# A change to a kernel

A Trainium2 kernel in raw Bass for eight cores. Each change is traced through the code before it is run; then its result is given, and at the end why.

## The inputs

From the reference program:

~~~python
kernel_name = 'mk_seq_postln_d1_jaxref_2048_3a6ed0'
~~~

The reference program's inputs, by name, type and shape, before any split over the cores:

~~~text
L0_attn_x: float32 [4, 2048, 2048]
L0_attn_Wq: float32 [2048, 2048]
L0_attn_Wk: float32 [2048, 2048]
L0_attn_Wv: float32 [2048, 2048]
L0_attn_Wo: float32 [2048, 2048]
L0_ffn_shared_w1: float32 [2, 2048, 1408]
L0_ffn_shared_b1: float32 [2, 1408]
L0_ffn_shared_w2: float32 [2, 1408, 2048]
L0_ffn_shared_b2: float32 [2, 2048]
L0_ffn_routed_w1: float32 [16, 2048, 1408]
L0_ffn_routed_b1: float32 [16, 1408]
L0_ffn_routed_w2: float32 [16, 1408, 2048]
L0_ffn_routed_b2: float32 [16, 2048]
L0_ffn_centroids: float32 [16, 2048]
L0_ffn_bias: float32 [16]
~~~

## The kernel

This version passes the check below. Parts that the changes do not touch are left out, as marked.

~~~python
import contextlib
import numpy as np
import ml_dtypes
import concourse.bass as bass
import concourse.mybir as mybir
from concourse.bass_utils import run_bass_kernel_spmd
F32 = mybir.dt.float32
BF16 = mybir.dt.bfloat16
I32 = mybir.dt.int32
U32 = mybir.dt.uint32
AF = mybir.ActivationFunctionType
ALU = mybir.AluOpType
AX = mybir.AxisListType
D = 2048
S = 2048
T = 1024
NT = 8
NH = 16
DH = 128
NF = 1408
FCH = 11
NR = 16
NE = 18
KR = 4
CAP = 320
LCAP = 384
INV = 0.08838834764831845
EPS = 1e-5
NEG = -1.0e30
EMPTY = 20000.0
NSLOT = 9
PRE_ATTN = 6
ENGINES = ("sync", "gpsimd", "tensor", "vector", "scalar")
SHARED = [(s, fc) for s in range(2) for fc in range(FCH)]
GROUPS = [SHARED[0:4], SHARED[4:8], SHARED[8:10], SHARED[10:12], SHARED[12:14],
          SHARED[14:16], SHARED[16:18], SHARED[18:22]]
FILL_AT = {0: 72, 3: 128, 5: 128, 7: 128, 9: 128, 11: 128}
TURN_AT = {(0, 4): 0, (0, 9): 1, (1, 4): 5}
PRE_EXPERTS = (0, 2, 4, 6, 8, 10, 12)
def pre_units():
    units = [("w1", s, fc) for s, fc in GROUPS[1]] + [("w2", s, fc) for s, fc in GROUPS[1]]
    for e in PRE_EXPERTS:
        units += [("w1", 2 + e, u) for u in range(FCH)] + [("w2", 2 + e, u) for u in range(FCH)]
    return units
PRE_UNITS = pre_units()
PRE_INDEX = {u: i for i, u in enumerate(PRE_UNITS)}
class SB:
    DMA_POOLS = {
# ... lines 49 to 54 left out
    def __init__(self):
        self.ops = {e: [] for e in ENGINES}
        self.cnt = {}
        self.pool_pos = {k: 0 for k in self.DMA_POOLS}
        self.emitted_wait = {}
    def branch_off(self):
        child = SB()
        child.cnt = dict(self.cnt)
        child.pool_pos = dict(self.pool_pos)
        child.emitted_wait = dict(self.emitted_wait)
        return child
    def dma(self, eng, fn, pool=None):
        pool = pool or eng
        sems = self.DMA_POOLS[pool]
        sem = sems[self.pool_pos[pool] % len(sems)]
        self.pool_pos[pool] += 1
        self.wait(eng, sem)
        self.do(eng, fn, sem, 16)
        return (sem, self.cnt[sem])
    def dma_total_marks(self, pool):
        return [(s, self.cnt.get(s, 0)) for s in self.DMA_POOLS[pool]]
    def wait_all(self, eng, marks):
        for s, v in marks:
            self.wait(eng, s, v)
    def do(self, eng, fn, sem=None, n=1):
        if sem is not None:
            self.cnt[sem] = self.cnt.get(sem, 0) + n
        self.ops[eng].append(("op", fn, sem, n))
    def wait(self, eng, sem, val=None):
        v = self.cnt.get(sem, 0) if val is None else val
        if v > 0 and self.emitted_wait.get((eng, sem), 0) < v:
            self.emitted_wait[(eng, sem)] = v
            self.ops[eng].append(("wait", sem, v))
    def mark(self, sem):
        return self.cnt.get(sem, 0)
    def vec(self, fn):
        self.do("vector", fn, "dv", 1)
        return ("dv", self.cnt["dv"])
    def vchain(self, fn):
        self.wait("vector", "dv")
        return self.vec(fn)
    def act(self, fn):
        self.do("scalar", fn, "ac", 1)
        return ("ac", self.cnt["ac"])
    def mm(self, fn, last):
        self.do("tensor", fn, "pe" if last else None, 1)
        return ("pe", self.cnt.get("pe", 0))
def kcount(i):
    return 256 * (i + 1)
def build_nc():
    nc = bass.Bass("TRN2", target_bir_lowering=False)
    xT = nc.dram_tensor("xT", [4 * 128, 16 * 512], F32, kind="ExternalInput").ap()
    xo = nc.dram_tensor("xo", [128, NT * D], F32, kind="ExternalInput").ap()
    wqkv = nc.dram_tensor("wqkv", [8 * 128, 3 * 4096], F32, kind="ExternalInput").ap()
    wo = nc.dram_tensor("wo", [128, 16 * D], F32, kind="ExternalInput").ap()
    w1x = nc.dram_tensor("w1x", [NE * 128, FCH * D], F32, kind="ExternalInput").ap()
    w2x = nc.dram_tensor("w2x", [NE * 128, FCH * D], F32, kind="ExternalInput").ap()
    b1x = nc.dram_tensor("b1x", [128, NE * FCH], F32, kind="ExternalInput").ap()
    b2x = nc.dram_tensor("b2x", [NE, D], F32, kind="ExternalInput").ap()
    cen = nc.dram_tensor("cen", [128, 16 * 16], F32, kind="ExternalInput").ap()
    m256 = nc.dram_tensor("m256", [128, 256], F32, kind="ExternalInput").ap()
    cbx = nc.dram_tensor("cbx", [128, 768], BF16, kind="ExternalInput").ap()
    cfx = nc.dram_tensor("cfx", [128, 192], F32, kind="ExternalInput").ap()
    out = nc.dram_tensor("out", [T, D], F32, kind="ExternalOutput").ap()
    u_scr = nc.dram_tensor("u_scr", [T, D], BF16).ap()
    y_scr = nc.dram_tensor("y_scr", [T * KR, D], F32).ap()
    list_scr = nc.dram_tensor("list_scr", [NR * LCAP, 1], F32).ap()
    wpre = nc.dram_tensor("wpre", [len(PRE_UNITS) * 128, D], BF16).ap()
    y_half = y_scr.rearrange("t (q c) -> (t q) c", q=2)
    y_quart = y_scr.rearrange("t (q c) -> (t q) c", q=4)
    ACOLS = 102400
    est = contextlib.ExitStack()
    def small(name, cols, dt):
        return est.enter_context(nc.sbuf_tensor(name, [128, cols], dt))
    ar = small("ar", ACOLS, BF16)
    cb_sb = small("cb_sb", 768, BF16)
    cf_sb = small("cf_sb", 192, F32)
    mask_sb = small("mask_sb", 256, BF16)
    cen_sb = small("cen_sb", 256, BF16)
    b1_sb = small("b1_sb", NE * FCH, F32)
    st_sb = small("st_sb", 16, F32)
    ln_sb = small("ln_sb", 64, F32)
    fill_sb = small("fill_sb", 48, F32)
    z_sb = small("z_sb", 128, F32)
    gk_sb = small("gk_sb", 32, F32)
    dest_sb = small("dest_sb", 32, U32)
    gidx_sb = small("gidx_sb", 48, U32)
    sidx_sb = small("sidx_sb", 96, U32)
    flag_sb = small("flag_sb", 8, I32)
    PP = est.enter_context(nc.psum_tensor("PP", [128, 4096], F32))
    ident_sb = cb_sb[:, 0:128]
    tri_sb = cb_sb[:, 128:256]
    ones_sb = cb_sb[:, 256:384]
    lower_sb = cb_sb[:, 384:640]
    zero_sb = cb_sb[:, 640:768]
    identf_sb = cf_sb[:, 0:128]
    ebase_sb = cf_sb[:, 128:144]
    bias_sb = cf_sb[:, 144:160]
    rid_sb = cf_sb[:, 160:192]
    negmx_sp = [st_sb[:, i:i + 1] for i in range(3)]
    lsum_sp = [st_sb[:, 3 + i:4 + i] for i in range(3)]
    linv_sp = [st_sb[:, 6 + i:7 + i] for i in range(3)]
    def carve(off, cols, dt=BF16):
        assert off + cols <= ACOLS
        v = ar[:, off:off + cols]
        return v.bitcast(dt) if dt != BF16 else v
    def psum_bank(b):
        return PP[:, b * 512:(b + 1) * 512]
    x_bf = carve(0, 32768)
# ... lines 164 to 181 left out
    G_bf = carve(80896, 1024)[0:NE, :]
    y_in = carve(98304, 4096, F32)
    def Hr(fc):
        return carve(29696 + fc * CAP, CAP) if fc < 9 else carve(79872 + (fc - 9) * CAP, CAP)
    big = [carve(69632, 2048), carve(71680, 2048)]
    tmp = [carve(73728 + 256 * i, 256, F32) for i in range(12)]
    sel_bf = carve(76800, 128)
    g_sb = carve(77056, 256, F32)
    def emit(plans):
        sb = SB()
        pre_mark = {}
        def precast(n):
            for unit in PRE_UNITS[len(pre_mark):len(pre_mark) + n]:
                kind, ge, u = unit
                k = PRE_INDEX[unit]
                src = w1x if kind == "w1" else w2x
                pre_mark[unit] = sb.dma("gpsimd", (lambda e, k=k, ge=ge, u=u, src=src: e.dma_start(
                    out=wpre[k * 128:(k + 1) * 128, :],
                    in_=src[ge * 128:(ge + 1) * 128, u * 2048:(u + 1) * 2048])), pool="pre")
# ... lines 201 to 204 left out
            sb.dma("gpsimd", lambda e: e.dma_start(out=cen_sb[:, :], in_=cen)),
            sb.dma("gpsimd", lambda e: e.dma_start(out=mask_sb[:, :], in_=m256)),
        ]
        sb.vec(lambda e: e.memset(fill_sb[:, :], EMPTY))
        sb.wait("sync", "dv")
        fill_mark = sb.dma("sync", lambda e: e.dma_start(out=list_scr.rearrange("(p j) c -> p (j c)", p=128),
                                                         in_=fill_sb[:, :]))
        def load_w(kind, g):
            c0 = "qkv".index(kind) * 4096
            return sb.dma("gpsimd", lambda e: e.dma_start(
                out=w_at[kind][:, :], in_=wqkv[g * 128:(g + 1) * 128, c0:c0 + 4096]))
        def load_x(c, hf):
            return sb.dma("gpsimd", lambda e: e.dma_start(
                out=x_bf[:, c * 8192 + hf * 4096: c * 8192 + (hf + 1) * 4096],
                in_=xT[c * 128:(c + 1) * 128, hf * 4096:(hf + 1) * 4096]))
# ... lines 220 to 231 left out
        BK_P = (4, 5)
        BK_T, BK_V = 6, 7
# ... lines 234 to 330 left out
        def next_w(kind, g):
            if g < 8:
                sb.wait("gpsimd", "pe", w_done[kind])
                w_ready[kind, g] = load_w(kind, g)
                precast(PRE_ATTN)
        for _ in proj_group(0):
            pass
        for kind in "qkv":
# ... lines 339 to 346 left out
        def fill(n):
            nonlocal fill_debt, fill_gen
            fill_debt += n
            while fill_debt > 0 and fill_gen is not None:
                got = next(fill_gen, None)
                if got is None:
                    fill_gen = None
                    break
                fill_debt -= got
            if fill_gen is None:
                fill_debt = 0.0
# ... lines 358 to 442 left out
        FILL_A, FILL_B, FILL_D = 3, 4, 4
# ... lines 444 to 477 left out
        for dn in range(4):
            wo_marks.append(sb.dma("gpsimd", (lambda e, dn=dn: e.dma_start(
                out=wo_sb[:, dn * 8192:(dn + 1) * 8192], in_=wo[:, dn * 8192:(dn + 1) * 8192]))))
        precast(len(PRE_UNITS))
        attn_pe = sb.mark("pe")
        attn_dv = sb.mark("dv")
        attn_ac = sb.mark("ac")
        order = [4, 5, 6, 0, 1, 2, 3, 7]
        xtm_ready = {}
        for ti in order:
            sb.wait("sync", "pe", proj_pe if ti in (4, 5, 6) else attn_pe)
            if ti not in (4, 5, 6):
                sb.wait("sync", "dv", attn_dv)
                sb.wait("sync", "ac", attn_ac)
            xtm_ready[ti] = sb.dma("sync", (lambda e, ti=ti: e.dma_start(
                out=x_tm[ti], in_=xo[:, ti * 2048:(ti + 1) * 2048])))
# ... lines 494 to 498 left out
        tp_free = {6: ("ac", attn_ac), 7: ("ac", ctx_evac_ac)}
        xhat_ready = {}
        gate_done = {}
        def ln_stats(ti, chunk):
            st = ln_sb[:, (ti % 2) * 32:(ti % 2) * 32 + 24]
            return sb.vchain(lambda e: e.bn_stats(st[:, chunk * 6:(chunk + 1) * 6],
                                                  x_tm[ti][:, chunk * 512:(chunk + 1) * 512]))
# ... lines 506 to 551 left out
        u_stored = []
        x2_ready = []
        def u_transpose(n, ti):
            par = n % 2
            sb.wait("tensor", *u_ready[ti])
            for half in range(2):
                bank = 6 + half
                sb.wait("tensor", *tp_free[bank])
                tb = psum_bank(bank).bitcast(BF16)
                for b in range(8):
                    dc = half * 8 + b
                    m = sb.mm((lambda e, b=b, dc=dc, tb=tb: e.transpose(
                        tb[:, b * 128:(b + 1) * 128], u_bf[par][:, dc * 128:(dc + 1) * 128], ident_sb)), b == 7)
                if half == 1:
                    u_freed[par] = u_freed[par] + [m]
                sb.wait("vector", *m)
                tp_free[bank] = sb.vec((lambda e, half=half, tb=tb: e.tensor_copy(
                    xhat3[:, half * 8:(half + 1) * 8, ti * 128:(ti + 1) * 128],
                    tb.rearrange("p (b t) -> p b t", b=8))))
            xhat_ready[ti] = tp_free[7]
        def gate_scores(ti):
            sb.wait("tensor", *xhat_ready[ti])
            for dc in range(16):
                m = sb.mm((lambda e, dc=dc: e.matmul(
                    PP[:, 5 * 512 + ti * 16: 5 * 512 + (ti + 1) * 16],
                    xhat[:, dc * 1024 + ti * 128: dc * 1024 + (ti + 1) * 128],
                    cen_sb[:, dc * 16:(dc + 1) * 16],
                    start=(dc == 0), stop=(dc == 15), skip_group_check=True)), dc == 15)
            gate_done[ti] = m
        sb.wait("tensor", "dv", attn_dv)
        for n, ti in enumerate(order):
# ... lines 583 to 589 left out
        ring = {"free": [], "plan": [], "at": {}, "load": {}, "used": [], "spare": None}
# ... lines 591 to 610 left out
        def pump():
            while ring["plan"] and ring["free"]:
                unit = ring["plan"].pop(0)
                slot, mark = ring["free"].pop(0)
                ring["at"][unit] = slot
                ring["load"][unit] = load_unit(unit, slot, mark)
            if not ring["plan"] and ring["spare"] is not None:
                ring["spare"] += ring["free"]
                ring["free"] = []
        def use(unit):
            if unit not in ring["used"]:
                ring["used"].append(unit)
            if plans is None:
                return ring_sb[0]
            sb.wait("tensor", *ring["load"][unit])
            return ring_sb[ring["at"][unit]]
        def release(unit, mark):
            if plans is None:
                return
            ring["free"].append((ring["at"].pop(unit), mark))
            pump()
        def set_plan(units):
            ring["plan"] = list(units)
            ring["used"] = []
            pump()
        rb = {}
        def take_bank():
            bank = next(iter(rb))
            sb.wait_all("tensor", rb.pop(bank))
            return bank
        def give_bank(bank, mark):
            rb[bank] = [mark]
        hs_free = [None]
        def w2_kind(ge):
            return "w2" if ge < 2 else "w2d"
        def dense_group(fcs, gate=None, bias2=False, after_tile=None, nt_outer=False):
            h_ready = {}
            pairs = [(j, nt) for j in range(len(fcs)) for nt in range(2)]
            if nt_outer:
                pairs = [(j, nt) for nt in range(2) for j in range(len(fcs))]
            for j, nt in pairs:
                ge, fc = fcs[j]
                bank = None
                for dc in range(16):
                    yield 1
                    if bank is None:
                        w = use(("w1", ge, fc))
                        bank = take_bank()
                        for ti in range(4 * nt, 4 * nt + 4):
                            sb.wait("tensor", *xhat_ready[ti])
                    m = sb.mm((lambda e, dc=dc, w=w, bank=bank, nt=nt: e.matmul(
                        psum_bank(bank), w[:, dc * 128:(dc + 1) * 128],
                        xhat[:, dc * 1024 + nt * 512: dc * 1024 + (nt + 1) * 512],
                        start=(dc == 0), stop=(dc == 15), skip_group_check=True)), dc == 15)
                sb.wait("scalar", *m)
                if hs_free[0] is not None:
                    sb.wait("scalar", *hs_free[0])
                h_ready[j] = sb.act((lambda e, j=j, nt=nt, bank=bank, c=ge * FCH + fc: e.activation(
                    Hs[j][:, nt * 512:(nt + 1) * 512], psum_bank(bank), AF.Relu, bias=b1_sb[:, c:c + 1])))
                give_bank(bank, h_ready[j])
                if nt == 1:
                    release(("w1", ge, fc), m)
            for ti in range(8):
                for dn in range(4):
                    bank = None
                    for j, (ge, fc) in enumerate(fcs):
                        yield 1
                        if bank is None:
                            bank = take_bank()
                        w = use((w2_kind(ge), ge, fc))
                        sb.wait("tensor", *h_ready[j])
                        last = j == len(fcs) - 1 and not bias2
                        m = sb.mm((lambda e, j=j, w=w, bank=bank, ti=ti, dn=dn, last=last: e.matmul(
                            psum_bank(bank), Hs[j][:, ti * 128:(ti + 1) * 128], w[:, dn * 512:(dn + 1) * 512],
                            start=(j == 0), stop=last, skip_group_check=True)), last)
                    if bias2:
                        w = use(("b2", 0, 0))
                        sb.wait("tensor", *g_ready)
                        m = sb.mm((lambda e, w=w, bank=bank, ti=ti, dn=dn: e.matmul(
                            psum_bank(bank), G_bf[:, ti * 128:(ti + 1) * 128], w[0:NE, dn * 512:(dn + 1) * 512],
                            start=False, stop=True, skip_group_check=True)), True)
                    sb.wait("vector", *m)
                    sb.wait("vector", *x2_ready[-1])
                    sc = 1.0 if gate is None else gate(ti)
                    xs = x_tm[ti][:, dn * 512:(dn + 1) * 512]
                    give_bank(bank, sb.vec((lambda e, xs=xs, bank=bank, sc=sc: e.scalar_tensor_tensor(
                        xs, psum_bank(bank), sc, xs, ALU.mult, ALU.add))))
                if after_tile is not None:
                    after_tile(ti)
            hs_free[0] = m
            for ge, fc in fcs:
                release((w2_kind(ge), ge, fc), m)
            if bias2:
                release(("b2", 0, 0), m)
        def final_norm(ti):
            for chunk in range(4):
                ln_stats(ti, chunk)
            m, rinv, bcol, _, _ = ln_scale(ti, False)
            sb.wait("scalar", *m)
            for hf in range(2):
                xs = x_tm[ti][:, hf * 1024:(hf + 1) * 1024]
                m = sb.act(lambda e, xs=xs: e.activation(xs, xs, AF.Identity, bias=bcol, scale=rinv))
                sb.wait("sync", *m)
                sb.dma("sync", (lambda e, xs=xs, hf=hf: e.dma_start(
                    out=out[ti * 128:(ti + 1) * 128, hf * 1024:(hf + 1) * 1024], in_=xs)), pool="store")
        def finish():
            for pool in ("store", "sync"):
                sb.wait_all("sync", sb.dma_total_marks(pool))
            for pool in ("gpsimd", "pre", "gs"):
                sb.wait_all("gpsimd", sb.dma_total_marks(pool))
        state = {"gen": None, "debt": 0.0}
        def spend(n):
            state["debt"] += n
            while state["debt"] > 0 and state["gen"] is not None:
                got = next(state["gen"], None)
                if got is None:
                    state["gen"] = None
                    break
                state["debt"] -= got
            if state["gen"] is None:
                state["debt"] = 0.0
        for dn in range(4):
            rb[dn] = [wo_free[dn]]
        set_plan(plans["common"] if plans else [])
        state["gen"] = dense_group(GROUPS[0], nt_outer=True)
        spend(40)
        u_transpose(7, order[7])
        spend(16)
        gate_scores(order[7])
        v8 = lambda ap: ap.rearrange("p (t e) -> p t e", t=8)
        v4 = lambda ap: ap.rearrange("p (t a b) -> p t a b", t=8, a=16)
        over = lambda ap, ax: v8(ap).unsqueeze(ax).to_broadcast([128, 8, 16, 16])
        per_e = lambda ap: ap.unsqueeze(1).to_broadcast([128, 8, 16])
        lower4 = lower_sb.rearrange("p (a b) -> p a b", a=16).unsqueeze(1).to_broadcast([128, 8, 16, 16])
# ... lines 745 to 749 left out
        rank, sel, kslot, gun, gsum, pos = tmp[0], tmp[1], tmp[2], tmp[3], tmp[4], tmp[5]
# ... lines 751 to 760 left out
        pbank = psum_bank(5)
# ... lines 762 to 768 left out
        for ti in range(8):
            pos_pe = sb.mm((lambda e, ti=ti: e.matmul(pbank[:, 128:144], ones_sb, sel_bf[:, ti * 16:(ti + 1) * 16],
                                                      start=(ti == 0), stop=(ti == 7), skip_group_check=True)), ti == 7)
        sb.vchain(lambda e: e.tensor_tensor(gun, z_sb[:, :], sel, ALU.mult))
        sb.vchain(lambda e: e.reduce_sum(gsum[:, 0:8], v8(gun), axis=AX.X))
        sb.vchain(lambda e: e.tensor_scalar(gsum[:, 0:8], gsum[:, 0:8], 1e-8, None, ALU.max))
        sb.vchain(lambda e: e.reciprocal(gsum[:, 0:8], gsum[:, 0:8]))
        gates_dv = sb.vchain(lambda e: e.tensor_tensor(
            v8(g_sb), v8(gun), gsum[:, 0:8].unsqueeze(2).to_broadcast([128, 8, 16]), ALU.mult))
        sb.vchain(lambda e: e.tensor_tensor(v4(big[0]), over(sel, 2), lower4, ALU.mult))
        sb.vchain(lambda e: e.reduce_sum(v8(kslot), v4(big[0]), axis=AX.X))
        sb.wait("vector", *pos_pe)
        sb.vchain(lambda e: e.reduce_max(gsum[:, 8:9], pbank[:, 128:144], axis=AX.X))
        flag_dv = sb.vchain(lambda e: e.tensor_scalar(flag_sb[:, 0:1], gsum[:, 8:9], CAP + 0.5, None, ALU.is_gt))
        sb.vchain(lambda e: e.tensor_tensor(v8(pos), v8(pbank[:, 0:128]), per_e(ebase_sb), ALU.add))
        sb.vchain(lambda e: e.tensor_tensor(pos, pos, sel, ALU.mult))
        for k in range(KR):
            dcol = tmp[6].rearrange("p (t k) -> p t k", k=KR)[:, 0:8, k]
            gcol = gk_sb[:, :].rearrange("p (t k) -> p t k", k=KR)[:, :, k]
            sb.vchain(lambda e, k=k: e.scalar_tensor_tensor(tmp[7], kslot, float(k), pos, ALU.is_equal, ALU.mult))
            sb.vchain(lambda e, dcol=dcol: e.reduce_sum(dcol, v8(tmp[7]), axis=AX.X))
            sb.vchain(lambda e, k=k: e.scalar_tensor_tensor(tmp[8], kslot, float(k), g_sb, ALU.is_equal, ALU.mult))
            sb.vchain(lambda e, gcol=gcol: e.reduce_sum(gcol, v8(tmp[8]), axis=AX.X))
        dest_dv = sb.vchain(lambda e: e.tensor_copy(dest_sb[:, :], tmp[6][:, 0:32]))
        spend(24)
        sb.wait("tensor", *gates_dv)
        gbk = [psum_bank(6), psum_bank(7)]
        for ti in range(8):
            sb.wait("tensor", *tp_free[6 + ti // 4])
            gt_pe = sb.mm((lambda e, ti=ti: e.transpose(
                gbk[ti // 4][0:16, (ti % 4) * 128:(ti % 4 + 1) * 128], g_sb[:, ti * 16:(ti + 1) * 16],
                identf_sb)), ti == 7)
        sb.vchain(lambda e: e.memset(G_bf, 1.0))
        sb.wait("vector", *gt_pe)
        sb.vchain(lambda e: e.tensor_copy(G_bf[0:16, 0:512], gbk[0][0:16, :]))
        g_ready = sb.vec(lambda e: e.tensor_copy(G_bf[0:16, 512:1024], gbk[1][0:16, :]))
        spend(100000)
        common_used = ring["used"] + ([("w1", s, fc) for s, fc in GROUPS[1]] + [("w2", s, fc) for s, fc in GROUPS[1]])
        assert not ring["plan"]
        rb.update({4: [flag_dv], 5: [dest_dv], 6: [g_ready], 7: [g_ready]})
        root = sb
        for eng in ENGINES:
            root.wait(eng, *flag_dv)
        saved = ({k: (dict(v) if k in ("at", "load") else v and list(v)) for k, v in ring.items()},
                 {b: list(v) for b, v in rb.items()}, list(hs_free))
        sb = root.branch_off()
        ring["spare"] = []
        set_plan([u for u in plans["dense"] if u not in ring["at"]] if plans else [])
# ... lines 817 to 826 left out
        finish()
        dense_ops, dense_used = sb.ops, ring["used"]
        sb = root.branch_off()
        ring, rb, hs_free = saved
        saved = None
        set_plan([u for u in plans["sparse"] if u not in ring["at"]] if plans else [])
        IOA = bass.IndirectOffsetOnAxis
        limit_regs = {}
        def limit(e, value):
            if value not in limit_regs:
                limit_regs[value] = e.to_reg(value)
            return limit_regs[value]
        sb.wait("gpsimd", *dest_dv)
        sb.wait("gpsimd", *fill_mark)
        for c in range(8 * KR):
            sb.dma("gpsimd", (lambda e, c=c: e.indirect_dma_start(
                out=list_scr, out_offset=IOA(ap=dest_sb[:, c:c + 1], axis=0),
                in_=rid_sb[:, c:c + 1], in_offset=None,
                bounds_check=limit(e, NR * LCAP - 1), oob_is_err=False)), pool="gs")
        sb.wait_all("gpsimd", sb.dma_total_marks("gs"))
        list_rows = list_scr.rearrange("(e s) c -> e (s c)", e=16)
        lrow = tmp[9]
        list_marks = []
        for r0, s0, n, c0 in ((0, 0, 128, 0), (16, 128, 128, 0), (32, 256, 64, 0), (32, 256, 64, 64)):
            list_marks.append(sb.dma("gpsimd", (lambda e, r0=r0, s0=s0, n=n, c0=c0: e.dma_start(
                out=lrow[r0:r0 + 16, c0:c0 + n], in_=list_rows[:, s0:s0 + n])), pool="gs"))
        def chain_groups():
            for grp in GROUPS[1:-1]:
                yield from dense_group(grp)
        l2_free = [rb.pop(b) for b in range(5)]
        state["gen"] = chain_groups()
        spend(len(GROUPS[1]) * 32)
        bank = take_bank()
        sb.wait_all("tensor", list_marks)
        m = sb.mm(lambda e, bank=bank: e.transpose(psum_bank(bank)[:, 0:48], lrow[0:48, :], identf_sb[0:48, 0:48]), True)
        sb.wait("vector", *m)
        rf, ri = tmp[10], tmp[11].bitcast(U32)
        sb.vec(lambda e, bank=bank: e.tensor_copy(rf[:, 0:48], psum_bank(bank)[:, 0:48]))
        m = sb.vec(lambda e, bank=bank: e.tensor_copy(ri[:, 0:48], psum_bank(bank)[:, 0:48]))
        give_bank(bank, m)
        gidx_ready = sb.vchain(lambda e: e.tensor_scalar(gidx_sb[:, :], ri[:, 0:48], 1023, None, ALU.bitwise_and))
        for h in range(2):
            sb.vec(lambda e, h=h: e.tensor_scalar(sidx_sb[:, h * 48:h * 48 + 32], rf[:, 0:32], 2.0, float(h),
                                                  ALU.mult, ALU.add))
# ... lines 871 to 878 left out
        def gather(j):
            sb.wait("gpsimd", *gidx_ready)
            sb.wait_all("gpsimd", u_stored)
            if xg_free[0] is not None:
                sb.wait("gpsimd", *xg_free[0])
# ... lines 884 to 891 left out
        def turn_batch(j, b):
            dcs = range(3 * b, min(3 * b + 3, 16))
            bank = take_bank()
            tb = psum_bank(bank).bitcast(BF16)
            for n, dc in enumerate(dcs):
                for t in range(3):
                    rows = 128 if t < 2 else 64
                    if b == 0 and n == 0:
                        sb.wait("tensor", *xg_ready[j][t])
                    m = sb.mm((lambda e, n=n, dc=dc, t=t, rows=rows: e.transpose(
                        tb[:, n * CAP + t * 128: n * CAP + t * 128 + rows],
                        xg[t][0:rows, dc * 128:(dc + 1) * 128], ident_sb[0:rows, 0:rows])),
                        n == len(dcs) - 1 and t == 2)
            sb.wait("vector", *m)
            if xgT_free[0] is not None:
                sb.wait("vector", *xgT_free[0])
            w = len(dcs) * CAP
            d0 = dcs[0] * CAP
            m2 = sb.vec(lambda e: e.tensor_copy(xgT[:, d0:d0 + w], tb[:, 0:w]))
            give_bank(bank, m2)
            xgT_ready[j, b] = m2
            if b == 5:
                xg_free[0] = m
                if j + 1 < NR:
                    gather(j + 1)
        gather(0)
        spend(40)
        for b in range(6):
            turn_batch(0, b)
            if b % 2:
                spend(6)
        hr_ready = {}
        hr_free = None
        y_freed = [[], []]
# ... lines 926 to 928 left out
        def have_ybuf():
            spare = dict(ring["spare"])
            for s in sorted(spare):
                if s in spare and s + 1 in spare:
                    ybufs.append([carve(2048 * s, 4096, F32), spare.pop(s), spare.pop(s + 1)])
            ring["spare"] = list(spare.items())
            return len(ybufs) > 0
        def combine_load(k, ti):
            buf, m0, m1 = ybufs.pop(0)
            for m in (m0, m1):
                if m is not None:
                    sb.wait("sync", *m)
            for i in range(13 + k):
                sb.wait_all("sync", y_done[i])
            for m in u_stored[-2:]:
                sb.wait("sync", *m)
            r0 = k * T + ti * 128
            return buf, sb.dma("sync", lambda e: e.dma_start(out=buf, in_=y_scr[r0:r0 + 128, :]))
        def combine_add(k, ti, buf, mark):
            sb.wait("vector", *mark)
            col = gk_sb[:, ti * KR + k: ti * KR + k + 1]
            m = sb.vchain(lambda e: e.scalar_tensor_tensor(x_tm[ti], buf, col, x_tm[ti], ALU.mult, ALU.add))
            ybufs.append([buf, m, None])
        pend = []
        def combine_step(k, step):
            n = step - 2
            if n >= 0 and n % 4 == 0 and n // 4 < 8 and have_ybuf():
                pend.append((k, n // 4) + combine_load(k, n // 4))
            if n >= 3 and (n - 3) % 4 == 0 and pend:
                combine_add(*pend.pop(0))
        for j in range(NR):
# ... lines 960 to 962 left out
            def tick(n):
                nonlocal step
                spend(n)
                if 13 <= j < 16:
                    combine_step(j - 13, step)
                step += 1
# ... lines 969 to 986 left out
            for h in range(2):
# ... lines 988 to 1018 left out
                for eng in ("vector", "scalar"):
                    sb.wait(eng, *m)
                    sb.wait_all(eng, y_freed[h])
                ev = {}
                for b in range(5):
# ... lines 1024 to 1045 left out
            hr_free = m
            while pend:
                combine_add(*pend.pop(0))
            if j == 12:
                spend(100000)
        gen = dense_group(GROUPS[-1], bias2=True, after_tile=final_norm)
        ybufs.append([carve(23552, 4096, F32), xg_free[0], None])
# ... lines 1053 to 1064 left out
        sparse_ops, sparse_used = sb.ops, ring["used"]
# ... lines 1066 to 1068 left out
    common_ops, dense_ops, sparse_ops, _ = emit(orders)
# ... lines 1070 to 1072 left out
    for name in names:
        sems[name] = sem_stack.enter_context(nc.semaphore(name))
    def play(e, items):
        merged = []
        for item in items:
            if item[0] == "wait" and merged and merged[-1][0] == "wait" and merged[-1][1] == item[1]:
                merged[-1] = item
            else:
                merged.append(item)
        for item in merged:
            if item[0] == "op":
                _, fn, sem, n = item
                ins = fn(e)
                if sem is not None:
                    ins.then_inc(sems[sem], n)
            else:
                e.wait_ge(sems[item[1]], item[2])
    with nc.Block() as blk:
        def runner(eng):
            def _run(e):
                play(e, common_ops[eng])
                flag = e.value_load(flag_sb[0:1, 0:1])
                with e.If(flag > 0):
                    play(e, dense_ops[eng])
                with e.If(flag < 1):
                    play(e, sparse_ops[eng])
            return _run
        blk.sync(runner("sync"))
        blk.gpsimd(runner("gpsimd"))
# ... lines 1102 to 1107 left out
def _host_inputs(inputs):
# ... lines 1109 to 1124 left out
    ebias = np.asarray(inputs["L0_ffn_bias"], dtype=f32)
    def qk_lay(W):
        r = W.reshape(16, 128, 8, 2, 128).transpose(2, 1, 0, 3, 4)
        return np.ascontiguousarray(r.reshape(8, 128, 4096))
    wq_l, wk_l, wv_l = qk_lay(Wq), qk_lay(Wk), qk_lay(Wv)
    wqkv = np.ascontiguousarray(
        np.concatenate([wq_l, wk_l, wv_l], axis=2).reshape(1024, 12288))
# ... lines 1132 to 1142 left out
    cen_l = np.ascontiguousarray(cen.T.reshape(16, 128, 16).transpose(1, 0, 2).reshape(128, 256))
    k_i, m_i = np.arange(128)[:, None], np.arange(128)[None, :]
    e_i = np.arange(16)
    cbx = np.zeros((128, 768), dtype=f32)
    cbx[:, 0:128] = k_i == m_i
    cbx[:, 128:256] = k_i < m_i
    cbx[:, 256:384] = 1.0
    cbx[:, 384:640] = (e_i[None, :] < e_i[:, None]).astype(f32).reshape(1, 256)
    cbx = cbx.astype(bf)
    cfx = np.zeros((128, 192), dtype=f32)
    cfx[:, 0:128] = k_i == m_i
    cfx[:, 128:144] = e_i * LCAP
    cfx[:, 144:160] = ebias
    for ti in range(8):
        for k in range(KR):
            cfx[:, 160 + ti * KR + k] = k * T + ti * 128 + np.arange(128)
    r_idx = np.arange(128)[:, None]
    masks = []
    for p in range(2):
# ... lines 1162 to 1179 left out
def kernel(**inputs):
    in_maps = _host_inputs(inputs)
    nc = build_nc()
    res = run_bass_kernel_spmd(nc, in_maps, core_ids=list(range(8)))
    full = np.empty((4, 2048, 2048), dtype=np.float32)
    for c in range(8):
        b, p = c // 2, c % 2
        o = np.asarray(res.results[c]["out"]).reshape(8, 128, 2048)
        blocks = full[b].reshape(16, 128, 2048)
        blocks[p::2] = o
    return full
~~~

## The check

Each version is built for the chip and then run in the instruction-level simulator with its race detector on. The run must end, and the outputs must be finite and agree with the reference within bounds. A version can fail by a data race, a semaphore race, a deadlock, NaN or inf, wrong values, a read of memory that it has not written, or a refusal by the build. The simulator fills memory that was never written with NaN and refuses most reads of bytes that still belong to an earlier tile.

## Change 1, to the kernel above

~~~diff
--- before.py
+++ after.py
@@ -27,16 +27,19 @@
 INV = 0.08838834764831845
 EPS = 1e-5
 NEG = -1.0e30
-EMPTY = 20000.0
+EMPTY = 16384.0
+SHIFT = 160.0
+FAR = 30000.0
 NSLOT = 9
 PRE_ATTN = 6
+PRE_WO = 16
 ENGINES = ("sync", "gpsimd", "tensor", "vector", "scalar")
 SHARED = [(s, fc) for s in range(2) for fc in range(FCH)]
 GROUPS = [SHARED[0:4], SHARED[4:8], SHARED[8:10], SHARED[10:12], SHARED[12:14],
           SHARED[14:16], SHARED[16:18], SHARED[18:22]]
-FILL_AT = {0: 72, 3: 128, 5: 128, 7: 128, 9: 128, 11: 128}
+FILL_AT = {0: 72, 3: 64, 7: 64, 11: 64, 12: 64, 13: 128, 14: 128, 15: 128}
 TURN_AT = {(0, 4): 0, (0, 9): 1, (1, 4): 5}
-PRE_EXPERTS = (0, 2, 4, 6, 8, 10, 12)
+PRE_EXPERTS = (0, 2, 4, 6, 8, 10, 14)
 def pre_units():
     units = [("w1", s, fc) for s, fc in GROUPS[1]] + [("w2", s, fc) for s, fc in GROUPS[1]]
     for e in PRE_EXPERTS:
@@ -113,12 +116,11 @@
     b2x = nc.dram_tensor("b2x", [NE, D], F32, kind="ExternalInput").ap()
     cen = nc.dram_tensor("cen", [128, 16 * 16], F32, kind="ExternalInput").ap()
     m256 = nc.dram_tensor("m256", [128, 256], F32, kind="ExternalInput").ap()
-    cbx = nc.dram_tensor("cbx", [128, 768], BF16, kind="ExternalInput").ap()
-    cfx = nc.dram_tensor("cfx", [128, 192], F32, kind="ExternalInput").ap()
+    cbx = nc.dram_tensor("cbx", [128, 1088], BF16, kind="ExternalInput").ap()
+    cfx = nc.dram_tensor("cfx", [128, 160], F32, kind="ExternalInput").ap()
     out = nc.dram_tensor("out", [T, D], F32, kind="ExternalOutput").ap()
     u_scr = nc.dram_tensor("u_scr", [T, D], BF16).ap()
     y_scr = nc.dram_tensor("y_scr", [T * KR, D], F32).ap()
-    list_scr = nc.dram_tensor("list_scr", [NR * LCAP, 1], F32).ap()
     wpre = nc.dram_tensor("wpre", [len(PRE_UNITS) * 128, D], BF16).ap()
     y_half = y_scr.rearrange("t (q c) -> (t q) c", q=2)
     y_quart = y_scr.rearrange("t (q c) -> (t q) c", q=4)
@@ -127,17 +129,15 @@
     def small(name, cols, dt):
         return est.enter_context(nc.sbuf_tensor(name, [128, cols], dt))
     ar = small("ar", ACOLS, BF16)
-    cb_sb = small("cb_sb", 768, BF16)
-    cf_sb = small("cf_sb", 192, F32)
+    cb_sb = small("cb_sb", 1088, BF16)
+    cf_sb = small("cf_sb", 160, F32)
     mask_sb = small("mask_sb", 256, BF16)
     cen_sb = small("cen_sb", 256, BF16)
     b1_sb = small("b1_sb", NE * FCH, F32)
     st_sb = small("st_sb", 16, F32)
     ln_sb = small("ln_sb", 64, F32)
-    fill_sb = small("fill_sb", 48, F32)
     z_sb = small("z_sb", 128, F32)
     gk_sb = small("gk_sb", 32, F32)
-    dest_sb = small("dest_sb", 32, U32)
     gidx_sb = small("gidx_sb", 48, U32)
     sidx_sb = small("sidx_sb", 96, U32)
     flag_sb = small("flag_sb", 8, I32)
@@ -147,10 +147,11 @@
     ones_sb = cb_sb[:, 256:384]
     lower_sb = cb_sb[:, 384:640]
     zero_sb = cb_sb[:, 640:768]
+    iota_sb = cb_sb[:, 768:1088]
     identf_sb = cf_sb[:, 0:128]
-    ebase_sb = cf_sb[:, 128:144]
-    bias_sb = cf_sb[:, 144:160]
-    rid_sb = cf_sb[:, 160:192]
+    bias_sb = cf_sb[:, 128:144]
+    low_sb = cf_sb[:, 144:152]
+    tile_sb = cf_sb[:, 152:160]
     negmx_sp = [st_sb[:, i:i + 1] for i in range(3)]
     lsum_sp = [st_sb[:, 3 + i:4 + i] for i in range(3)]
     linv_sp = [st_sb[:, 6 + i:7 + i] for i in range(3)]
@@ -187,6 +188,9 @@
     tmp = [carve(73728 + 256 * i, 256, F32) for i in range(12)]
     sel_bf = carve(76800, 128)
     g_sb = carve(77056, 256, F32)
+    lrow = carve(77312, 2 * LCAP, F32)
+    vz = carve(23552, 4096)
+    one_hot = [carve(98304 + CAP * i, CAP) for i in range(12)]
     def emit(plans):
         sb = SB()
         pre_mark = {}
@@ -205,10 +209,6 @@
             sb.dma("gpsimd", lambda e: e.dma_start(out=cen_sb[:, :], in_=cen)),
             sb.dma("gpsimd", lambda e: e.dma_start(out=mask_sb[:, :], in_=m256)),
         ]
-        sb.vec(lambda e: e.memset(fill_sb[:, :], EMPTY))
-        sb.wait("sync", "dv")
-        fill_mark = sb.dma("sync", lambda e: e.dma_start(out=list_scr.rearrange("(p j) c -> p (j c)", p=128),
-                                                         in_=fill_sb[:, :]))
         def load_w(kind, g):
             c0 = "qkv".index(kind) * 4096
             return sb.dma("gpsimd", lambda e: e.dma_start(
@@ -478,7 +478,7 @@
         for dn in range(4):
             wo_marks.append(sb.dma("gpsimd", (lambda e, dn=dn: e.dma_start(
                 out=wo_sb[:, dn * 8192:(dn + 1) * 8192], in_=wo[:, dn * 8192:(dn + 1) * 8192]))))
-        precast(len(PRE_UNITS))
+        precast(PRE_WO)
         attn_pe = sb.mark("pe")
         attn_dv = sb.mark("dv")
         attn_ac = sb.mark("ac")
@@ -641,6 +641,7 @@
         def give_bank(bank, mark):
             rb[bank] = [mark]
         hs_free = [None]
+        x_mark = {}
         def w2_kind(ge):
             return "w2" if ge < 2 else "w2d"
         def dense_group(fcs, gate=None, bias2=False, after_tile=None, nt_outer=False):
@@ -693,8 +694,11 @@
                     sb.wait("vector", *x2_ready[-1])
                     sc = 1.0 if gate is None else gate(ti)
                     xs = x_tm[ti][:, dn * 512:(dn + 1) * 512]
-                    give_bank(bank, sb.vec((lambda e, xs=xs, bank=bank, sc=sc: e.scalar_tensor_tensor(
-                        xs, psum_bank(bank), sc, xs, ALU.mult, ALU.add))))
+                    if (ti, dn) in x_mark:
+                        sb.wait("vector", *x_mark[ti, dn])
+                    x_mark[ti, dn] = sb.vec((lambda e, xs=xs, bank=bank, sc=sc: e.scalar_tensor_tensor(
+                        xs, psum_bank(bank), sc, xs, ALU.mult, ALU.add)))
+                    give_bank(bank, x_mark[ti, dn])
                 if after_tile is not None:
                     after_tile(ti)
             hs_free[0] = m
@@ -732,6 +736,7 @@
         for dn in range(4):
             rb[dn] = [wo_free[dn]]
         set_plan(plans["common"] if plans else [])
+        precast(len(PRE_UNITS))
         state["gen"] = dense_group(GROUPS[0], nt_outer=True)
         spend(40)
         u_transpose(7, order[7])
@@ -769,48 +774,71 @@
         for ti in range(8):
             pos_pe = sb.mm((lambda e, ti=ti: e.matmul(pbank[:, 128:144], ones_sb, sel_bf[:, ti * 16:(ti + 1) * 16],
                                                       start=(ti == 0), stop=(ti == 7), skip_group_check=True)), ti == 7)
+        sb.vchain(lambda e: e.tensor_tensor(v4(big[0]), over(sel, 2), lower4, ALU.mult))
+        sb.vchain(lambda e: e.reduce_sum(v8(kslot), v4(big[0]), axis=AX.X))
+        sb.wait("vector", *pos_pe)
+        sb.vchain(lambda e: e.reduce_max(gsum[:, 8:9], pbank[:, 128:144], axis=AX.X))
+        flag_dv = sb.vchain(lambda e: e.tensor_scalar(flag_sb[:, 0:1], gsum[:, 8:9], CAP + 0.5, None, ALU.is_gt))
+        sb.vchain(lambda e: e.tensor_scalar(pos, sel, -FAR, FAR - SHIFT, ALU.mult, ALU.add))
+        pos_dv = sb.vchain(lambda e: e.tensor_tensor(pos, pos, pbank[:, 0:128], ALU.add))
+        sb.vchain(lambda e: e.memset(vz, 0.0))
+        vz3 = vz.rearrange("p (t c) -> p t c", t=8)
+        low_at, high_at = vz3[:, :, 0:511:34], vz3[:, :, 1:512:34]
+        sb.vchain(lambda e: e.tensor_copy(low_at, low_sb.unsqueeze(2).to_broadcast([128, 8, 16])))
+        vz_dv = sb.vchain(lambda e: e.scalar_tensor_tensor(
+            high_at, v8(kslot), 8.0, tile_sb.unsqueeze(2).to_broadcast([128, 8, 16]), ALU.mult, ALU.add))
+        oh_free = [None] * len(one_hot)
+        sb.wait("tensor", *vz_dv)
+        sb.wait("tensor", *pos_dv)
+        sb.wait_all("vector", u_stored)
+        for n in range(16 * 8):
+            ei, ti = divmod(n, 8)
+            buf = n % len(one_hot)
+            if oh_free[buf] is not None:
+                sb.wait("vector", *oh_free[buf])
+            m = sb.vec(lambda e, buf=buf, c=ti * 16 + ei: e.tensor_scalar(
+                one_hot[buf], iota_sb, pos[:, c:c + 1], None, ALU.is_equal))
+            if ti == 0:
+                spend(6)
+            sb.wait("tensor", *m)
+            oh_free[buf] = sb.mm((lambda e, buf=buf, n=n, c=ti * 512 + ei * 32: e.matmul(
+                pbank[0:32, 0:CAP], vz[:, c:c + 32], one_hot[buf],
+                start=(n == 0), stop=(n == 127), skip_group_check=True)), True)
+        list_pe = oh_free[127 % len(one_hot)]
+        sb.wait("vector", *list_pe)
+        sb.vec(lambda e: e.tensor_copy(lrow[0:32, 0:CAP], pbank[0:32, 0:CAP]))
+        list_dv = sb.vec(lambda e: e.tensor_copy(lrow[0:32, CAP:LCAP], pbank[0:32, 256:CAP]))
         sb.vchain(lambda e: e.tensor_tensor(gun, z_sb[:, :], sel, ALU.mult))
         sb.vchain(lambda e: e.reduce_sum(gsum[:, 0:8], v8(gun), axis=AX.X))
         sb.vchain(lambda e: e.tensor_scalar(gsum[:, 0:8], gsum[:, 0:8], 1e-8, None, ALU.max))
         sb.vchain(lambda e: e.reciprocal(gsum[:, 0:8], gsum[:, 0:8]))
         gates_dv = sb.vchain(lambda e: e.tensor_tensor(
             v8(g_sb), v8(gun), gsum[:, 0:8].unsqueeze(2).to_broadcast([128, 8, 16]), ALU.mult))
-        sb.vchain(lambda e: e.tensor_tensor(v4(big[0]), over(sel, 2), lower4, ALU.mult))
-        sb.vchain(lambda e: e.reduce_sum(v8(kslot), v4(big[0]), axis=AX.X))
-        sb.wait("vector", *pos_pe)
-        sb.vchain(lambda e: e.reduce_max(gsum[:, 8:9], pbank[:, 128:144], axis=AX.X))
-        flag_dv = sb.vchain(lambda e: e.tensor_scalar(flag_sb[:, 0:1], gsum[:, 8:9], CAP + 0.5, None, ALU.is_gt))
-        sb.vchain(lambda e: e.tensor_tensor(v8(pos), v8(pbank[:, 0:128]), per_e(ebase_sb), ALU.add))
-        sb.vchain(lambda e: e.tensor_tensor(pos, pos, sel, ALU.mult))
         for k in range(KR):
-            dcol = tmp[6].rearrange("p (t k) -> p t k", k=KR)[:, 0:8, k]
             gcol = gk_sb[:, :].rearrange("p (t k) -> p t k", k=KR)[:, :, k]
-            sb.vchain(lambda e, k=k: e.scalar_tensor_tensor(tmp[7], kslot, float(k), pos, ALU.is_equal, ALU.mult))
-            sb.vchain(lambda e, dcol=dcol: e.reduce_sum(dcol, v8(tmp[7]), axis=AX.X))
             sb.vchain(lambda e, k=k: e.scalar_tensor_tensor(tmp[8], kslot, float(k), g_sb, ALU.is_equal, ALU.mult))
-            sb.vchain(lambda e, gcol=gcol: e.reduce_sum(gcol, v8(tmp[8]), axis=AX.X))
-        dest_dv = sb.vchain(lambda e: e.tensor_copy(dest_sb[:, :], tmp[6][:, 0:32]))
-        spend(24)
+            gk_dv = sb.vchain(lambda e, gcol=gcol: e.reduce_sum(gcol, v8(tmp[8]), axis=AX.X))
+        spend(100000)
+        gbk = [take_bank(), take_bank()]
         sb.wait("tensor", *gates_dv)
-        gbk = [psum_bank(6), psum_bank(7)]
         for ti in range(8):
-            sb.wait("tensor", *tp_free[6 + ti // 4])
             gt_pe = sb.mm((lambda e, ti=ti: e.transpose(
-                gbk[ti // 4][0:16, (ti % 4) * 128:(ti % 4 + 1) * 128], g_sb[:, ti * 16:(ti + 1) * 16],
+                psum_bank(gbk[ti // 4])[0:16, (ti % 4) * 128:(ti % 4 + 1) * 128], g_sb[:, ti * 16:(ti + 1) * 16],
                 identf_sb)), ti == 7)
         sb.vchain(lambda e: e.memset(G_bf, 1.0))
         sb.wait("vector", *gt_pe)
-        sb.vchain(lambda e: e.tensor_copy(G_bf[0:16, 0:512], gbk[0][0:16, :]))
-        g_ready = sb.vec(lambda e: e.tensor_copy(G_bf[0:16, 512:1024], gbk[1][0:16, :]))
-        spend(100000)
+        sb.vchain(lambda e: e.tensor_copy(G_bf[0:16, 0:512], psum_bank(gbk[0])[0:16, :]))
+        g_ready = sb.vec(lambda e: e.tensor_copy(G_bf[0:16, 512:1024], psum_bank(gbk[1])[0:16, :]))
+        give_bank(gbk[0], g_ready)
+        give_bank(gbk[1], g_ready)
         common_used = ring["used"] + ([("w1", s, fc) for s, fc in GROUPS[1]] + [("w2", s, fc) for s, fc in GROUPS[1]])
         assert not ring["plan"]
-        rb.update({4: [flag_dv], 5: [dest_dv], 6: [g_ready], 7: [g_ready]})
+        rb.update({4: [flag_dv], 5: [list_dv], 6: [tp_free[6]], 7: [tp_free[7]]})
         root = sb
         for eng in ENGINES:
             root.wait(eng, *flag_dv)
         saved = ({k: (dict(v) if k in ("at", "load") else v and list(v)) for k, v in ring.items()},
-                 {b: list(v) for b, v in rb.items()}, list(hs_free))
+                 {b: list(v) for b, v in rb.items()}, list(hs_free), dict(x_mark))
         sb = root.branch_off()
         ring["spare"] = []
         set_plan([u for u in plans["dense"] if u not in ring["at"]] if plans else [])
@@ -827,7 +855,7 @@
         finish()
         dense_ops, dense_used = sb.ops, ring["used"]
         sb = root.branch_off()
-        ring, rb, hs_free = saved
+        ring, rb, hs_free, x_mark = saved
         saved = None
         set_plan([u for u in plans["sparse"] if u not in ring["at"]] if plans else [])
         IOA = bass.IndirectOffsetOnAxis
@@ -836,20 +864,6 @@
             if value not in limit_regs:
                 limit_regs[value] = e.to_reg(value)
             return limit_regs[value]
-        sb.wait("gpsimd", *dest_dv)
-        sb.wait("gpsimd", *fill_mark)
-        for c in range(8 * KR):
-            sb.dma("gpsimd", (lambda e, c=c: e.indirect_dma_start(
-                out=list_scr, out_offset=IOA(ap=dest_sb[:, c:c + 1], axis=0),
-                in_=rid_sb[:, c:c + 1], in_offset=None,
-                bounds_check=limit(e, NR * LCAP - 1), oob_is_err=False)), pool="gs")
-        sb.wait_all("gpsimd", sb.dma_total_marks("gs"))
-        list_rows = list_scr.rearrange("(e s) c -> e (s c)", e=16)
-        lrow = tmp[9]
-        list_marks = []
-        for r0, s0, n, c0 in ((0, 0, 128, 0), (16, 128, 128, 0), (32, 256, 64, 0), (32, 256, 64, 64)):
-            list_marks.append(sb.dma("gpsimd", (lambda e, r0=r0, s0=s0, n=n, c0=c0: e.dma_start(
-                out=lrow[r0:r0 + 16, c0:c0 + n], in_=list_rows[:, s0:s0 + n])), pool="gs"))
         def chain_groups():
             for grp in GROUPS[1:-1]:
                 yield from dense_group(grp)
@@ -857,14 +871,23 @@
         state["gen"] = chain_groups()
         spend(len(GROUPS[1]) * 32)
         bank = take_bank()
-        sb.wait_all("tensor", list_marks)
-        m = sb.mm(lambda e, bank=bank: e.transpose(psum_bank(bank)[:, 0:48], lrow[0:48, :], identf_sb[0:48, 0:48]), True)
+        sb.wait("tensor", *list_dv)
+        for c in range(3):
+            m = sb.mm((lambda e, bank=bank, c=c: e.transpose(
+                psum_bank(bank)[:, c * 32:(c + 1) * 32], lrow[0:32, c * 128:(c + 1) * 128], identf_sb[0:32, 0:32])),
+                c == 2)
         sb.wait("vector", *m)
-        rf, ri = tmp[10], tmp[11].bitcast(U32)
-        sb.vec(lambda e, bank=bank: e.tensor_copy(rf[:, 0:48], psum_bank(bank)[:, 0:48]))
-        m = sb.vec(lambda e, bank=bank: e.tensor_copy(ri[:, 0:48], psum_bank(bank)[:, 0:48]))
+        parts = psum_bank(bank)[:, 0:96].rearrange("p (n c) -> p n c", c=2)
+        rf, void, ri = tmp[9][:, 0:48], tmp[10][:, 0:48], tmp[11].bitcast(U32)[:, 0:48]
+        sb.vec(lambda e: e.tensor_copy(rf, parts[:, :, 0]))
+        sb.vec(lambda e: e.tensor_scalar(void, parts[:, :, 1], 0.0, EMPTY - 0.0, ALU.is_equal, ALU.mult))
+        sb.vchain(lambda e: e.tensor_tensor(rf, rf, void, ALU.add))
+        m = sb.vchain(lambda e: e.tensor_scalar(void, parts[:, :, 1], 128.0, -128.0, ALU.mult, ALU.add))
         give_bank(bank, m)
-        gidx_ready = sb.vchain(lambda e: e.tensor_scalar(gidx_sb[:, :], ri[:, 0:48], 1023, None, ALU.bitwise_and))
+        sb.vchain(lambda e: e.tensor_scalar(void, void, 0.0, None, ALU.max))
+        sb.vchain(lambda e: e.tensor_tensor(rf, rf, void, ALU.add))
+        sb.vchain(lambda e: e.tensor_copy(ri, rf))
+        gidx_ready = sb.vchain(lambda e: e.tensor_scalar(gidx_sb[:, :], ri, T - 1 + int(EMPTY), None, ALU.bitwise_and))
         for h in range(2):
             sb.vec(lambda e, h=h: e.tensor_scalar(sidx_sb[:, h * 48:h * 48 + 32], rf[:, 0:32], 2.0, float(h),
                                                   ALU.mult, ALU.add))
@@ -918,8 +941,7 @@
         spend(40)
         for b in range(6):
             turn_batch(0, b)
-            if b % 2:
-                spend(6)
+            spend(3)
         hr_ready = {}
         hr_free = None
         y_freed = [[], []]
@@ -949,6 +971,8 @@
             col = gk_sb[:, ti * KR + k: ti * KR + k + 1]
             m = sb.vchain(lambda e: e.scalar_tensor_tensor(x_tm[ti], buf, col, x_tm[ti], ALU.mult, ALU.add))
             ybufs.append([buf, m, None])
+            for dn in range(4):
+                x_mark[ti, dn] = m
         pend = []
         def combine_step(k, step):
             n = step - 2
@@ -1046,7 +1070,7 @@
             hr_free = m
             while pend:
                 combine_add(*pend.pop(0))
-            if j == 12:
+            if j == NR - 1:
                 spend(100000)
         gen = dense_group(GROUPS[-1], bias2=True, after_tile=final_norm)
         ybufs.append([carve(23552, 4096, F32), xg_free[0], None])
@@ -1092,10 +1116,10 @@
             def _run(e):
                 play(e, common_ops[eng])
                 flag = e.value_load(flag_sb[0:1, 0:1])
+                with e.If(flag < 1):
+                    play(e, sparse_ops[eng])
                 with e.If(flag > 0):
                     play(e, dense_ops[eng])
-                with e.If(flag < 1):
-                    play(e, sparse_ops[eng])
             return _run
         blk.sync(runner("sync"))
         blk.gpsimd(runner("gpsimd"))
@@ -1143,19 +1167,18 @@
     cen_l = np.ascontiguousarray(cen.T.reshape(16, 128, 16).transpose(1, 0, 2).reshape(128, 256))
     k_i, m_i = np.arange(128)[:, None], np.arange(128)[None, :]
     e_i = np.arange(16)
-    cbx = np.zeros((128, 768), dtype=f32)
+    cbx = np.zeros((128, 1088), dtype=f32)
     cbx[:, 0:128] = k_i == m_i
     cbx[:, 128:256] = k_i < m_i
     cbx[:, 256:384] = 1.0
     cbx[:, 384:640] = (e_i[None, :] < e_i[:, None]).astype(f32).reshape(1, 256)
+    cbx[:, 768:1088] = np.arange(CAP) - SHIFT
     cbx = cbx.astype(bf)
-    cfx = np.zeros((128, 192), dtype=f32)
+    cfx = np.zeros((128, 160), dtype=f32)
     cfx[:, 0:128] = k_i == m_i
-    cfx[:, 128:144] = e_i * LCAP
-    cfx[:, 144:160] = ebias
-    for ti in range(8):
-        for k in range(KR):
-            cfx[:, 160 + ti * KR + k] = k * T + ti * 128 + np.arange(128)
+    cfx[:, 128:144] = ebias
+    cfx[:, 144:152] = k_i
+    cfx[:, 152:160] = np.arange(8) + 1
     r_idx = np.arange(128)[:, None]
     masks = []
     for p in range(2):
~~~

### Trace

1. Hunks in order.
 - Constants: `EMPTY` 16384, `SHIFT`, `FAR`, `PRE_WO`; `FILL_AT` keys; expert 14 replaces 12 in `PRE_EXPERTS`.
 - `cbx`/`cb_sb` 768→1088 columns (`iota_sb`), `cfx`/`cf_sb` 192→160 (`low_sb`, `tile_sb`). `list_scr`, `fill_sb`, `dest_sb` and the fill DMA go.
 - New carves: `lrow` 77312..78080, `vz` 23552..27648, `one_hot` 98304..102144.
 - `precast` split around `set_plan`. `x_mark` added.
 - Routing block: one-hot matmuls into bank 5 replace the indirect scatter. Gate transposes move from banks 6/7 to banks from `take_bank`.
 - Sparse branch: three transposes, index arithmetic, `gidx` mask 17407. `spend` amounts change; the drain moves from j=12 to j=15. The two `If` bodies swap. Host tables follow.

2. Fill amounts. Old total: 72+5*128 = 712. New: 72+64*4+128*3 = 72+256+384 = 712. The consuming loop is left out, so placement cannot be traced; the total matches.

3. Precast. Are marks missing when `set_plan(common)` pumps? `pre_mark` grows in `PRE_UNITS` order, whose first 8 units are GROUPS[1]. The common plan is GROUPS[0] plus GROUPS[1], 16 units. `precast(PRE_WO)` alone marks at least 16, so every precast unit that the common plan could need is marked. The remaining units (162 in all) follow before the sparse plan. Closed.

4. One-hot values. `pos = sel*-30000 + 29840`, plus the rank in PSUM. Selected: rank-160. Unselected: at least 29840. `iota_sb` holds -160..159, exact in bf16 since magnitudes stay below 256. Rank 0 matches column 0 and rank 319 column 319. The scalar pointer `pos[:, c:c+1]` is fp32 and the bf16 input is converted to fp32, so the compare is exact.

5. `vz` layout. `0:511:34` gives 0,34,...,510, which is 16 entries; `1:512:34` gives 1,...,511, also 16. Block ei spans 32ei..32ei+31. Its own entry 34ei sits at offset 2ei: 0 for ei=0, 14 for ei=7, 30 for ei=15. The neighbour 34(ei+1) is at offset 2ei+34, outside; 34(ei-1) is at 2ei-34, below the block. Thus row 2ei gets low (0..127), row 2ei+1 gets `8*kslot+ti+1` (at most 40), exact in bf16. Each expert/rank has one token, so sums stay exact.

6. Bank 5. Does the first list matmul overwrite data still to be read? `sb.wait("tensor", *pos_dv)` follows `reduce_max` over 128:144 and the add over 0:128, both earlier dv ticks, and `*vz_dv` covers `vz`. For n=0 `start` clears; n=1..127 accumulate. The interleaved `spend(6)` writes only banks 0..3. Reads wait `list_pe`. No other group opens in bank 5.

7. One-hot buffers. n=0..11 use fresh buffers; n=12 reuses buffer 0 after waiting on `oh_free[0]` (the PE tick of n=0); n=127 uses buffer 7, matching `127 % 12`. Each `mm` increments, since `last` is True. Is `pos` visible to plain `vec` ops? The memset of `vz` is a `vchain` after `pos_dv`, so its wait already covers `pos`. `wait_all("vector", u_stored)` covers DMA readers at 98304, and the last u transpose was already awaited by vector before its copy.

8. Carves. The tenant of `vz`'s bytes is partly unseen; xg is there at the end by `carve(23552, 4096, F32), xg_free[0]`. Printed first writer in the sparse branch: `gather(0)`, which waits `gidx_ready`, a dv tick after the list matmuls. `lrow` starts exactly where `g_sb` ends (77056+256) and ends below Hr at 79872. Whether Hs or another carve overlaps cannot be seen (lines 164 to 181 are left out). `lrow` fits a gap in the visible map.

9. List copies. `lrow[:,0:320]` and `lrow[:,320:384]` (from 256:320) write disjoint columns; `list_dv` is the later tick. Every column read by the three transposes is written. Transpose c yields psum columns c*32+2e+h, so `parts[:, n, h]` has n = 16c+e, the old `gidx` layout; rows 64..127 of c=2 duplicate as the old fourth list DMA did.

10. Index arithmetic. Valid: low+128*(high-1) = k*1024+ti*128+p, equal to the removed `rid` table. Empty: 0+16384, then max(-128,0)=0, giving 16384. Every dependent read has a `vchain` in front; the two plain `vec` ops write different tiles. `sidx` for an empty is at least 32768, beyond 8192 half rows, as 40000 was.

11. Mask 17407 = 1023+16384. A valid rid below 4096 keeps its low ten bits. An empty now becomes 16384, out of `u_scr`'s 1024 rows, where formerly 20000&1023 = 544 was inside. Does `gather` bound-check? Its lines are left out. `limit(e, value)` caches several values and the mask keeps bit 14 on purpose, which fits a bounded gather that skips rows. Skipped rows leave older xg bytes. The rows of one token stay in its own columns in L1 and its own row in L2, and the scatter drops that row. No printed line turns this into a fault.

12. Gate transposes. After `spend(100000)` the generator is finished, so all of banks 0..3 are in `rb`; two are taken with their marks awaited, and given back with `g_ready`. The copy of the second bank is later on dv, so one mark covers both. Banks 6/7 enter `rb` with `tp_free`, their last readers. Bank 5 enters with `list_dv`. Closed.

13. Flag. All engines wait `flag_dv` after common emission, and `flag_sb` is not rewritten. Swapping mutually exclusive `If`s keeps the semaphore history of whichever branch runs.

14. Drain moved to j=15. Dense adds now alternate with combine adds on `x_tm`. `combine_add` is a `vchain` (waits all dv); dense waits `x_mark[ti, dn]`, set by both. The saved copy `dict(x_mark)` is restored for sparse. Could `have_ybuf` be false and drop a tile? Ring slots become spare only when the plan is empty. Even in the old version, at j=13, 66 expert units plus the last group remained, far above 9 slots, so an initial `ybufs` entry in the unseen lines 926-928 must serve. One entry suffices: load at n%4==0, returned at n%4==3.

15. Ring. Plans come from a dry pass with identical `spend` counts, so first-use order matches. GROUPS[2..6] hold at most two w2 units while an expert runs, as during earlier experts. Banks 5,6,7 stay the shared pool. Waits are emitted after their increments in one sequential order, so no cycle arises.

16. Space in bytes per partition: arena 204800; smalls 2176+640+512+512+792+64+256+512+128+192+384+32 = 6200; total 211000 against about 208 KiB. It fits.

17. Weighing. No printed line produces a fault. Riskiest new access: the list matmuls over bank 5, closed by `sb.wait("tensor", *pos_dv)`. Residual doubt sits in the hidden gather bounds, hidden carves and hidden fill loop. The forecast is that it passes.

Verdict before the run: it passes the check (chance of passing: 77 in 100).

### Result

The version passed the check. It also gave the right result on a Trainium2 chip.

## Why change 1 passed

A near version failed with a data race:

~~~text
RaceCondition: Single-core race (core 0)
READ(ar) without proper synchronization with prior op WRITE(ar) which is DVE instruction #1170, but this READ is only synchronized with DVE instructions through #1169.
Prior Instruction I-36213 : DVE TensorScalarPtr out=[dt.float32@ar_set+40960:[[51200, 128], [1, 2048]]] in=[dt.float32@ar_set+49152:[[51200, 128], [1, 2048]], dt.float32@gk_sb_set+16:[[32, 128], [1, 1]], dt.float32@ar_set+40960:[[51200, 128], [1, 2048]]] op0=AluOpType.mult reverse0=False op1=AluOpType.add reverse1=False apply_transpose=False is_tensor_scalar_addr=False is_scalar_tensor_tensor=True is_tensor_tensor_scan=False negate_second_output=False  update:S[dv]++1
[cut]
~~~

From that version to this one:

~~~diff
--- before.py
+++ after.py
@@ -642,4 +642,5 @@
             rb[bank] = [mark]
         hs_free = [None]
+        x_mark = {}
         def w2_kind(ge):
             return "w2" if ge < 2 else "w2d"
@@ -694,6 +695,9 @@
                     sc = 1.0 if gate is None else gate(ti)
                     xs = x_tm[ti][:, dn * 512:(dn + 1) * 512]
-                    give_bank(bank, sb.vec((lambda e, xs=xs, bank=bank, sc=sc: e.scalar_tensor_tensor(
-                        xs, psum_bank(bank), sc, xs, ALU.mult, ALU.add))))
+                    if (ti, dn) in x_mark:
+                        sb.wait("vector", *x_mark[ti, dn])
+                    x_mark[ti, dn] = sb.vec((lambda e, xs=xs, bank=bank, sc=sc: e.scalar_tensor_tensor(
+                        xs, psum_bank(bank), sc, xs, ALU.mult, ALU.add)))
+                    give_bank(bank, x_mark[ti, dn])
                 if after_tile is not None:
                     after_tile(ti)
@@ -835,5 +839,5 @@
             root.wait(eng, *flag_dv)
         saved = ({k: (dict(v) if k in ("at", "load") else v and list(v)) for k, v in ring.items()},
-                 {b: list(v) for b, v in rb.items()}, list(hs_free))
+                 {b: list(v) for b, v in rb.items()}, list(hs_free), dict(x_mark))
         sb = root.branch_off()
         ring["spare"] = []
@@ -852,5 +856,5 @@
         dense_ops, dense_used = sb.ops, ring["used"]
         sb = root.branch_off()
-        ring, rb, hs_free = saved
+        ring, rb, hs_free, x_mark = saved
         saved = None
         set_plan([u for u in plans["sparse"] if u not in ring["at"]] if plans else [])
@@ -968,4 +972,6 @@
             m = sb.vchain(lambda e: e.scalar_tensor_tensor(x_tm[ti], buf, col, x_tm[ti], ALU.mult, ALU.add))
             ybufs.append([buf, m, None])
+            for dn in range(4):
+                x_mark[ti, dn] = m
         pend = []
         def combine_step(k, step):
~~~

The easiest place to break was `x_tm`. `spend(100000)` moved from `if j == 12:` to `if j == NR - 1:`, while combine steps run for `13 <= j < 16`. Shared-expert adds can now fall between combine adds, and both are read-modify-writes of the same rows on VectorE.

`combine_add` uses `vchain`, so it waits for every earlier `dv` tick. The dense add uses plain `vec` and had waited only for its matmul and `x2_ready[-1]`. The new `sb.wait("vector", *x_mark[ti, dn])`, fed by both writers, orders it.

The near version lacks those lines. Its message shows a combine add, #1170. The scalar at `gk_sb_set+16` gives ti=4, k=0, and the input at float offset 49152 is `y_in`. A later read is synchronized only through #1169, the tick that `vchain` awaited before #1170. The reader is cut off, but the diff adds waits only in front of the dense add, and with them the version passes, so the reader is a dense add into tile 4.

The deciding rule is in the message, and the Trainium skill's VectorE page agrees: the drain does not make a same-engine read-after-write safe between two consecutive instructions with no semaphore. In the kernel before the change, the drain at j=12 ended the chained groups before the first combine add. What separates the last combine adds from the last group is partly in left-out lines.

The trace in hindsight. The forecast was right. Step 14 decided it: it saw dense and combine adds alternate on `x_tm` and named `x_mark` as the guard. Step 17 ranked bank 5 as riskiest; the near run points to `x_tm` instead. Steps 7 and 8 rest on unprinted carves, step 11 on the hidden gather, step 15 partly on hidden expert code, step 2 on the hidden fill loop; the pass settles these for the simulator and this input. Step 14 inferred an initial `ybufs` entry, and the message's offset 49152 supports `y_in`. The trace left out that `one_hot` starts where `y_in` does, at 98304. Recounts of 712, 162, 17407, 544 and 211000 bytes hold.

To carry over. When a drain point moves so that two streams of in-place adds on one tile can interleave on VectorE, check that each add waits for the last writer of that tile, since queue order on the engine does not cover a read-after-write.
